# A change to a kernel

A Trainium2 kernel in Tile. Each change is traced through the code before it is run; then its result is given, and at the end why.

## The inputs

From the reference program:

~~~python
kernel_name = 'mk_sandwich_d1_jaxref_r8_e9f66d'
~~~

The reference program's inputs, by name, type and shape:

~~~text
L0_attn_x: float32 [1, 2048, 256]
L0_attn_wq_codes: float32 [256, 2048]
L0_attn_wq_scales: float32 [8, 2048]
L0_attn_bq: float32 [2048]
L0_attn_wk_codes: float32 [256, 2048]
L0_attn_wk_scales: float32 [8, 2048]
L0_attn_bk: float32 [2048]
L0_attn_wv_codes: float32 [256, 2048]
L0_attn_wv_scales: float32 [8, 2048]
L0_attn_bv: float32 [2048]
L0_attn_wo_codes: float32 [2048, 256]
L0_attn_wo_scales: float32 [64, 256]
L0_attn_bo: float32 [256]
L0_ffn_Wr: float32 [256, 8]
L0_ffn_Wg: float32 [8, 256, 176]
L0_ffn_Wu: float32 [8, 256, 176]
L0_ffn_Wd: float32 [8, 176, 256]
~~~

## The kernel

This version passes the check below. Parts that the changes do not touch are left out, as marked.

~~~python
from contextlib import ExitStack
import concourse.bass as bass
import concourse.tile as tile
from concourse import bass_isa, mybir
from concourse.masks import make_identity
from concourse._compat import with_exitstack
F32 = mybir.dt.float32
F32R = mybir.dt.float32r
BF = mybir.dt.bfloat16
HP = mybir.dt.float16
I32 = mybir.dt.int32
U32 = mybir.dt.uint32
AF = mybir.ActivationFunctionType
ALU = mybir.AluOpType
AX = mybir.AxisListType
PSUM = bass.MemoryType.PSUM
DRAM = bass.MemoryType.DRAM
S = 2048
D = 256
NH = 16
F = NH * 128
NT = S // 128
E = 8
I = 176
EI = E * I
NCH = EI // 128
EPS = 1e-5
ISQ = 1.0 / 128.0 ** 0.5
XS = 1024.0
PS = 16384.0
POOL_COLS = 512
@with_exitstack
def sandwich(
    ctx: ExitStack,
    tc: tile.TileContext,
    x: bass.AP,
# ... lines 37 to 46 left out
    wo_scales: bass.AP,
    bo: bass.AP,
    wr: bass.AP,
    wg: bass.AP,
    wu: bass.AP,
    wd: bass.AP,
    sel8: bass.AP,
    out: bass.AP,
):
    nc = tc.nc
    const = ctx.enter_context(tc.tile_pool(name="const", bufs=1))
    dram = ctx.enter_context(tc.tile_pool(name="dram", bufs=1, space=DRAM))
    ot_d = [dram.tile([128, 2, NH, 2, 256], HP, name=f"ot_d{b}") for b in range(4)]
    nhalf = const.tile([128, 4], F32)
    nc.gpsimd.memset(nhalf, -0.5)
    bT = const.tile([128, 3, NH], F32)
    bqs = const.tile([128, 2, NH], F32)
    sig = const.tile([128, 4, 3], F32)
    ssc = const.tile([128, 2], F32)
    sgv = const.tile([128, 1], F32)
    def rstd_of(mv, n, pool):
        v = pool.tile([128, n], F32, name="ln_v")
        nc.vector.tensor_scalar(v, mv[:, :, 1], EPS, None, ALU.add)
        r = pool.tile([128, n], F32, name="ln_r")
        nc.gpsimd.tensor_tensor(r, v, nhalf[:, :n], ALU.pow)
        return r
    manual = ctx.enter_context(tc.manual_schedule())
    ident = const.tile([128, 128], F32)
    iota8 = const.tile([128, 8], F32)
    one3 = const.tile([3, 128], F32)
    bvT = bT[:, 2]
    bv3 = const.tile([128, NH, 3], BF)
    rst = const.tile([128, 2, E], F32)
    rw = const.tile([128, 2, 2, E], F32R)
    res = const.tile([128, 2, NH], F32)
    def tail_consts(i):
        if i == 0:
            nc.sync.dma_start(out=rst, in_=wr.rearrange("(kc p) e -> p kc e", p=128))
            nc.gpsimd.iota(iota8, [[1, 8]], base=0, channel_multiplier=0,
                           allow_small_or_imprecise_dtypes=True)
        else:
            nc.gpsimd.tensor_copy(bv3[:, :, 0], bvT)
            nc.gpsimd.tensor_tensor(res[:, 0], bvT, bv3[:, :, 0], ALU.subtract)
            nc.gpsimd.tensor_copy(bv3[:, :, 1], res[:, 0])
            nc.gpsimd.tensor_tensor(res[:, 1], res[:, 0], bv3[:, :, 1], ALU.subtract)
            nc.gpsimd.tensor_copy(bv3[:, :, 2], res[:, 1])
            nc.gpsimd.tensor_copy(rw[:, 0], rst)
            nc.gpsimd.tensor_tensor(rw[:, 1], rst, rw[:, 0].bitcast(F32), ALU.subtract)
    small = ctx.enter_context(tc.tile_pool(name="small", bufs=4))
    proj_ctx = ExitStack()
    xpool = proj_ctx.enter_context(tc.tile_pool(name="xT", bufs=1, side="right"))
    xnT = xpool.tile([128, NT, 4, 128], HP)
    wpool = proj_ctx.enter_context(tc.tile_pool(name="w", bufs=2, side="right"))
    stage = proj_ctx.enter_context(tc.tile_pool(name="stage", bufs=1, side="right"))
    W = {}
    raw = {}
    def load_w(p, which, piece):
        codes, scales = {
            "q": (wq_codes, wq_scales),
            "k": (wk_codes, wk_scales),
            "v": (wv_codes, wv_scales),
        }[which]
        cols = bass.ts(p, 256)
        if piece == 0:
            raw[(p, which)] = (
                stage.tile([128, 2, 256], F32, name="st_s"),
                stage.tile([128, 2, 256], F32, name="st_c"),
            )
        sc, cd = raw[(p, which)]
# ... lines 116 to 121 left out
        else:
            kc = piece - 4
            nc.gpsimd.dma_start(out=cd[:, kc], in_=codes[bass.ts(kc, 128), cols])
    def weight_steps(h, t):
        if h % 2 == 1:
            v_at, p = 3, (h + 3) // 2
        else:
            v_at, p = None, h // 2 + 1
        if p >= NH // 2:
            return
        if h == 0:
            plan = {
                1: ("v", (0, 1, 2)), 2: ("v", (3, 4, 5)), 14: ("q", (0, 1, 2)),
                15: ("q", (3, 4, 5)),
            }
            plan.update({6 + i: ("k", (i,)) for i in range(6)})
            done = {5: "v", 13: "k"}
        elif v_at is None:
            plan = {i: ("k", (i,)) for i in range(6)}
            plan.update({8 + i: ("q", (i,)) for i in range(6)})
            done = {7: "k", 15: "q"}
        else:
            plan = {v_at + i: ("v", (i,)) for i in range(6)}
            done = {v_at + 7: "v"}
        if h == 1 and t == 1:
            dequant(1, "q")
        if t in plan:
            which, pieces = plan[t]
            for i in pieces:
                load_w(p, which, i)
        if t in done:
            dequant(p, done[t])
    IX = {"q": 0, "k": 1, "v": 2}
    def scale_s(which):
        f = sig[:, 2, IX[which] : IX[which] + 1]
        ps, sc, cd = raw[(0, which)]
        nc.scalar.activation(sc, ps, AF.Copy, scale=f)
        raw[(0, which)] = (sc, cd)
    def dequant(p, which):
        sc, cd = raw.pop((p, which))
        f = sig[:, 2, IX[which] : IX[which] + 1]
        if p > 0:
            nc.gpsimd.tensor_scalar(sc, sc, f, 1.0, ALU.mult, ALU.mult)
        w = wpool.tile([128, 2, 256], BF, name="w" + which)
        nc.gpsimd.tensor_tensor(w, cd, sc, ALU.mult)
        W[(p, which)] = w
    psA = ctx.enter_context(tc.tile_pool(name="psA", bufs=1, space=PSUM))
    psS = ctx.enter_context(tc.tile_pool(name="psS", bufs=3, space=PSUM))
    def s_pair():
        return psS.tile([128, 2, 512], F32, name="s", tag="s", bufs=3)
    kqv = ctx.enter_context(tc.tile_pool(name="kqv", bufs=2))
    soft_ctx, pt_ctx = ExitStack(), ExitStack()
    K = {}
    Q = {}
    V = {}
    pending = []
    def flush():
        while pending:
            pending.pop(0)()
    def proj_psum(tag):
        if tag == "s":
            return s_pair()[:, 0]
        return psA.tile([128, 512], F32, name="pj", tag=tag)
    def proj_qk(which, h, b, tag="pj", wide=None):
        w = W[(h // 2, which)]
        bias = bqs[:, IX[which], h : h + 1]
        ps = proj_psum(tag)
        col = bass.ts(h % 2, 128)
        n = 0
        for kc in range(2):
            for hl in range(2):
                nc.tensor.matmul(
                    ps, w[:, kc, col], xnT[:, 4 * b : 4 * b + 4, hl * 2 + kc, :],
                    start=(n == 0), stop=(n == 3),
                )
                n += 1
        t = kqv.tile([128, 2, 512], HP, name=which + "T", bufs=8 if which == "k" else 2)
        if wide is None:
            nc.scalar.activation(t[:, 0, :], ps, AF.Identity, bias=bias)
            pending.append(lambda: nc.vector.scalar_tensor_tensor(
                t[:, 1, :], ps, bias, t[:, 0, :], ALU.add, ALU.subtract
            ))
        else:
            t32 = wide.tile([128, 512], F32, name="t32")
            nc.scalar.activation(t32, ps, AF.Identity, bias=bias)
            nc.gpsimd.tensor_copy(t[:, 0, :], t32)
            nc.gpsimd.tensor_tensor(t[:, 1, :], t32, t[:, 0, :], ALU.subtract)
        (Q if which == "q" else K)[(h, b)] = t
    def proj_v(p, t0, n, tag="pj", wide=None):
        w = W[(p, "v")]
        ps = proj_psum(tag)
        for j in range(n):
            i = 0
            for kc in range(2):
                for hl in range(2):
                    nc.tensor.matmul(
                        ps[:, bass.ts(j, 256)], xnT[:, t0 + j, hl * 2 + kc, :],
                        w[:, kc, :], start=(i == 0), stop=(i == 3),
                    )
                    i += 1
        if t0 % 4 == 0:
            V[(p, t0 // 4)] = kqv.tile([128, 2, 4, 256], HP, name="v", bufs=8)
        v = V[(p, t0 // 4)]
        sl = slice(t0 % 4, t0 % 4 + n)
        psv = ps[:, : n * 256].rearrange("p (t d) -> p t d", d=256)
        if wide is None:
            nc.scalar.copy(v[:, 0, sl, :], psv)
            pending.append(lambda: nc.vector.tensor_tensor(
                v[:, 1, sl, :], psv, v[:, 0, sl, :], ALU.subtract
            ))
        else:
            t32 = wide.tile([128, 512], F32, name="t32")[:, : n * 256].rearrange(
                "p (t d) -> p t d", d=256
            )
            nc.scalar.copy(t32, psv)
            nc.gpsimd.tensor_copy(v[:, 0, sl, :], t32)
            nc.gpsimd.tensor_tensor(v[:, 1, sl, :], t32, v[:, 0, sl, :], ALU.subtract)
    with tc.tile_pool(name="start", bufs=4) as st:
        xv = x.rearrange("b (c p t) d -> p (b c) t d", p=128, t=4)
        xts = [st.tile([128, 4, D], F32, name="xt") for c in range(4)]
        s8 = st.tile([8, 2, 128], F32, bufs=1)
        smax = st.tile([128, 3, 128], F32, bufs=1)
        b48 = st.tile([48, 128], F32, bufs=1)
        sc8 = st.tile([8, 3, 256], F32, bufs=1)
# ... lines 246 to 257 left out
        for i, (which, codes, scales) in enumerate(
            (("k", wk_codes, wk_scales), ("q", wq_codes, wq_scales), ("v", wv_codes, wv_scales))
        ):
            nc.gpsimd.dma_start(out=sc8[:, i], in_=scales[:, 0:256])
            cd = st.tile([128, 2, 256], F32, name="cd0", bufs=3)
# ... lines 263 to 268 left out
        def scale_bcast(which, ps):
            i, cd = cds[which]
            for kc in range(2):
                nc.tensor.matmul(
                    ps[:, bass.ts(kc, 256)], s8[:, kc], sc8[:, i], start=True, stop=True
                )
            sc = st.tile([128, 2, 256], F32, name="sc0", bufs=3)
            raw[(0, which)] = (ps.rearrange("p (k n) -> p k n", k=2), sc, cd)
        sm = st.tile([128, 8], F32, bufs=1)
        t3 = st.tile([3, 6], F32, bufs=1)
        sgp = {}
        def sig_bias():
            ps = psA.tile([128, 512], F32, name="bps", tag="pj")
            nc.tensor.transpose(ps[:, :48], b48, ident[:48, :48])
            sgp["b"] = ps
        def sig_local():
            ps = sgp["b"][:, :48].rearrange("p (i h) -> p i h", i=3)
            nc.vector.tensor_reduce(
                sm[:, 3:5], ps[:, 0:2], AX.X, ALU.max, apply_absolute_value=True
            )
            nc.vector.scalar_tensor_tensor(
                sm[:, 0:2], sm[:, 3:5], 1.0 / XS, sm[:, 0:2], ALU.mult, ALU.max
            )
            nc.vector.tensor_copy(bT, ps)
        def sig_rows():
            ps = psA.tile([128, 512], F32, name="smt", tag="pj")
            nc.tensor.transpose(ps[:3, :128], sm[:, 0:3], ident)
            sgp["t"] = ps
        def sig_pow():
            nc.vector.tensor_reduce(t3[:, 0:1], sgp["t"][:3, :128], AX.X, ALU.max)
            nc.vector.tensor_scalar(t3[:, 1:2], t3[:, 0:1], 1e-30, None, ALU.max)
            nc.vector.tensor_scalar(
                t3.bitcast(I32)[:, 2:3], t3.bitcast(I32)[:, 1:2], 0x7F800000, None,
                ALU.bitwise_and,
            )
            nc.vector.tensor_scalar(t3[:, 3:6], ident[:3, :3], t3[:, 2:3], None, ALU.mult)
            ps = psA.tile([128, 512], F32, name="sgb", tag="pj")
            nc.tensor.matmul(ps[:, :3], one3, t3[:, 3:6], start=True, stop=True)
            sgp["s"] = ps
        def sig_all():
            nc.vector.tensor_scalar(sig[:, 0], sgp["s"][:, :3], 0.125, None, ALU.mult)
            nc.vector.reciprocal(sig[:, 1], sig[:, 0])
            nc.vector.tensor_scalar(sig[:, 2], sig[:, 1], 1.0 / XS, None, ALU.mult)
        def sig_rest():
            for i in range(2):
                nc.vector.tensor_scalar(
                    bqs[:, i], bT[:, i], sig[:, 1, i : i + 1], None, ALU.mult
                )
            nc.vector.scalar_tensor_tensor(
                ssc[:, 0:1], sig[:, 0, 0:1], ISQ, sig[:, 0, 1:2], ALU.mult, ALU.mult
            )
            nc.vector.tensor_scalar(ssc[:, 1:2], ssc[:, 0:1], -1.0, None, ALU.mult)
        mvs, rs, nbs, xns, xps = {}, {}, {}, {}, {}
        def ln0_stats(c, between=None):
            mvs[c] = st.tile([128, 4, 2], F32, name="mv")
            bs = st.tile([128, 4, 6], F32, name="bs")
# ... lines 325 to 330 left out
            v = st.tile([128, 4], F32, name="v0")
# ... lines 332 to 334 left out
            rs[c] = st.tile([128, 4], F32, name="r0")
            nc.gpsimd.tensor_tensor(rs[c], v, nhalf, ALU.pow)
        def ln0_nb(c):
            nbs[c] = st.tile([128, 4], F32, name="nb0")
            nc.vector.scalar_tensor_tensor(
                nbs[c], mvs[c][:, :, 0], -1.0, rs[c], ALU.mult, ALU.mult
            )
        def ln0_norm(c, eng):
            xns[c] = st.tile([128, 4, D], F32, name="xn", bufs=4)
# ... lines 344 to 355 left out
        def ln0_tr(c):
            xps[c] = s_pair()
            for t in range(4):
                for kc in range(2):
                    nc.tensor.transpose(
                        xps[c][:, kc, bass.ts(t, 128)], xns[c][:, t, bass.ts(kc, 128)], ident
                    )
        def xn_part(c, hl):
            return xnT[:, 4 * c : 4 * c + 4, 2 * hl : 2 * hl + 2, :].rearrange(
                "p t k q -> p k t q"
            )
        def ln0_high(c):
            nc.scalar.copy(
                xn_part(c, 0), xps[c].rearrange("p k (t q) -> p k t q", q=128)
            )
        def ln0_low(c):
            nc.vector.tensor_tensor(
                xn_part(c, 1), xps[c].rearrange("p k (t q) -> p k t q", q=128),
                xn_part(c, 0), ALU.subtract,
            )
# ... lines 376 to 390 left out
        scale_bcast("v", psA.tile([128, 512], F32, name="scv", tag="pv"))
# ... lines 392 to 422 left out
    pt = pt_ctx.enter_context(tc.tile_pool(name="pt", bufs=2, reuse_waits="tile"))
    soft = soft_ctx.enter_context(tc.tile_pool(name="soft", bufs=2, reuse_waits="tile"))
    PT, PTL = {}, {}
    def scores_half(h, t, half, m):
        q = Q[(h, t // 4)]
        qc = bass.ts(t % 4, 128)
# ... lines 429 to 437 left out
        return s
    def negmax(m):
        nc.vector.tensor_scalar(
            m[:, 2:3], m[:, 0:1], m[:, 1:2], ssc[:, 1:2], ALU.max, ALU.mult
        )
    def softmax(pair, m):
        p = soft.tile([128, S], F32, name="p")
        for i, s in enumerate(pair):
            nc.scalar.activation(
                p[:, bass.ts(i, 1024)], s,
                AF.Exp, bias=m[:, 2:3], scale=ssc[:, 0:1], accum_out=m[:, 3 + i : 4 + i],
            )
        return p
    def recip(m):
        nc.vector.tensor_scalar(
            m[:, 5:6], m[:, 3:4], m[:, 4:5], 1.0 / PS, ALU.add, ALU.mult
        )
        nc.vector.reciprocal(m[:, 6:7], m[:, 5:6])
    def high_part(h, t, m, p):
        ph = soft.tile([128, S], HP, name="ph", bufs=3)
        nc.scalar.activation(ph, p, AF.Copy, scale=m[:, 6:7])
        if t % 4 == 0:
            PT[(h, t // 4)] = pt.tile([128, 4, 16, 128], HP, name="pth")
        nc.sync.dma_start_transpose(
            out=PT[(h, t // 4)][:, t % 4], in_=ph
        )
        return ph
    LOW = {}
    def low_half(half, h, t, m, p, ph):
        if half == 0:
            LOW[(h, t)] = soft.tile([128, S], HP, name="pl")
# ... lines 469 to 473 left out
        if half == 1:
            if t % 4 == 0:
                PTL[(h, t // 4)] = pt.tile([128, 4, 16, 128], HP, name="ptl")
            nc.sync.dma_start_transpose(
                out=PTL[(h, t // 4)][:, t % 4], in_=LOW.pop((h, t))
            )
    pvps = {}
    def halves(t):
        return t.rearrange("p (f q) -> p f q", f=2)
    PV_ORDER = [(c, i) for c in range(16) for i in (0, 1)]
    PV_ORDER += [(c, 2) for c in range(16)]
    def pv_part(h, b, e):
        if e == 0:
            pvps[(h, b)] = psA.tile([128, 512], F32, name="pv")
        ps = pvps[(h, b)]
        dc = bass.ts(h % 2, 128)
        for n in range(6 * e, 6 * e + 6):
            c, i = PV_ORDER[n]
            d = (PTL if i == 2 else PT)[(h, b)]
            nc.tensor.matmul(
                ps, V[(h // 2, c // 4)][:, i % 2, c % 4, dc], d[:, :, c, :],
                start=(n == 0), stop=(n == 47),
            )
        if e == 7:
            if (h, b) == (NH - 1, 3):
                o = kqv.tile([128, 2, 2, 256], HP, name="o_last", tag="v", bufs=8)
                ps2 = halves(ps)
                nc.scalar.activation(o[:, :, 0, :], ps2, AF.Copy, scale=1.0 / PS)
                nc.vector.scalar_tensor_tensor(
                    o[:, :, 1, :], ps2, 1.0 / PS, o[:, :, 0, :], ALU.mult, ALU.subtract
                )
            else:
                o = soft.tile([128, 2, 2, 256], HP, name="o", bufs=1)
                t32 = soft.tile([128, 512], F32, name="t32")
                nc.scalar.activation(t32, ps, AF.Copy, scale=1.0 / PS)
                nc.gpsimd.tensor_copy(o[:, :, 0, :], halves(t32))
                nc.gpsimd.tensor_tensor(
                    o[:, :, 1, :], halves(t32), o[:, :, 0, :], ALU.subtract
                )
            nc.gpsimd.dma_start(
                out=ot_d[b][:, :, h].rearrange("p f l q -> p f (l q)"),
                in_=o.rearrange("p f l q -> p f (l q)"),
            )
    QK = {0: ("q", 0, 1), 2: ("k", 1, 0), 4: ("q", 0, 2), 6: ("k", 1, 1),
          8: ("q", 0, 3), 10: ("k", 1, 2), 12: ("q", 1, 0), 14: ("k", 1, 3)}
    def fill(h, t):
        p = h // 2
        if h == 0 and t < 6:
            proj_v(0, 4 + 2 * t, 2, "pv")
        if t in QK:
            kind, dh, b = QK[t]
            if h + dh < NH:
                proj_qk(kind, h + dh, b, wide=soft)
        elif h % 2 == 0:
            if t in (3, 5) and h > 0:
                proj_v(p, 12 + (t - 3) // 2, 1, wide=soft)
            elif t == 7 and h > 0:
                proj_v(p, 14, 2, wide=soft)
            elif t >= 9 and p + 1 < NH // 2:
                proj_v(p + 1, (t - 9) // 2, 1, wide=soft)
        elif p + 1 < NH // 2:
            proj_v(p + 1, 4 + t // 2, 1, wide=soft)
    def pv_unit(u):
        n, e = divmod(u - PVLAG, 8)
        if 0 <= n < 4 * NH:
            pv_part(n // 4, n % 4, e)
    wo = []
    so = wo_scales.rearrange("(h b) n -> b h n", b=4)
    co = wo_codes.rearrange("(h p) n -> p h n", p=128)
    wo_raw = {}
    def load_wo_part(j, part):
        hs = slice(2 * j, 2 * j + 2)
        if part == 0:
            wo_raw[j] = (
                stage.tile([128, 2, D], F32, name="wos", tag="st_s"),
                stage.tile([128, 2, D], F32, name="woc", tag="st_c"),
            )
        sc, cd = wo_raw[j]
        if part < 2:
            for b in (2 * part, 2 * part + 1):
                nc.gpsimd.dma_start(
                    out=sc[32 * b : 32 * b + 32],
                    in_=so[b : b + 1, hs].to_broadcast([32, 2, D]),
                )
        else:
            nc.gpsimd.dma_start(out=cd, in_=co[:, hs])
    def load_wo(j, pool, tags, bufs):
        hs = slice(2 * j, 2 * j + 2)
        sc = pool.tile([128, 2, D], F32, name="wos", tag=tags[0], bufs=bufs)
        for b in range(4):
            nc.scalar.dma_start(
                out=sc[32 * b : 32 * b + 32],
                in_=so[b : b + 1, hs].to_broadcast([32, 2, D]),
            )
        cd = pool.tile([128, 2, D], F32, name="woc", tag=tags[1], bufs=bufs)
        nc.sync.dma_start(out=cd, in_=co[:, hs])
        wo_raw[j] = (sc, cd)
    def dequant_wo(j):
        sc, cd = wo_raw.pop(j)
        if j % 4 == 0:
            wo.append(kqv.tile([128, 8, D], BF, name="wo", tag="v", bufs=8))
        hs = slice(2 * (j % 4), 2 * (j % 4) + 2)
        nc.gpsimd.tensor_tensor(wo[j // 4][:, hs], cd, sc, ALU.mult)
    def bias_row():
        pb = psA.tile([128, 512], F32, name="pb", tag="pj")
        for h in range(NH):
            nc.tensor.matmul(
                pb[:3, :D], bv3[:, h, :], wo[h // 8][:, h % 8, :],
                start=(h == 0), stop=(h == NH - 1),
            )
        b3 = small.tile([3, D], F32, name="b3", bufs=1)
        nc.scalar.copy(b3, pb[:3, :D])
        return b3
    def bias_row2(b3):
        pb2 = psA.tile([128, 512], F32, name="pb2", tag="pj")
        nc.tensor.matmul(pb2[:, :D], one3, b3, start=True, stop=True)
        nc.vector.tensor_tensor(crow, pb2[:, :D], crow, ALU.add)
    def split_piece(dst, stg, on_pool):
        nc.scalar.copy(dst[0], stg)
        eng = nc.gpsimd if on_pool else nc.vector
        eng.tensor_tensor(dst[1], stg, dst[0].bitcast(F32), ALU.subtract)
    gu_raw = {}
    def load_gu(src, i, pool, tag, bufs, eng=None):
        kc, eh = divmod(i, 2)
        stg = pool.tile([128, 4, I], F32, name="gu_raw", tag=tag, bufs=bufs)
        (eng or nc.sync).dma_start(
            out=stg,
            in_=src.rearrange("e (kc p) i -> kc p e i", p=128)[kc][:, 4 * eh : 4 * eh + 4],
        )
        return stg
    def split_gu(dst, i, stg, on_pool):
        kc, eh = divmod(i, 2)
        cs = slice(64 * eh, 64 * eh + 64)
        split_piece(
            (dst[:, 0, kc, :, cs], dst[:, 1, kc, :, cs]),
            stg.rearrange("p e i -> p (e i)").rearrange("p (r c) -> p c r", c=NCH), on_pool,
        )
    OIN = {}
    def load_oi(b, half, j, tag="kT"):
        oi = kqv.tile(
            [128, 4, 2, 256], HP, name="oi", tag=tag, bufs={"kT": 8, "v": 8}[tag]
        )
        nc.sync.dma_start(
            out=oi.rearrange("p h l q -> p (h l q)"),
            in_=ot_d[b][:, half, 4 * j : 4 * j + 4].rearrange("p h l q -> p (h l q)"),
        )
        OIN[(b, half, j)] = oi
    PVLAG = 13
    NS = NH * NT
    prev = None
    gw, crow = None, None
    gst = {}
    WO_LOAD = (0, 2, 4, 6, 8)
    WG_LOAD = (7, 9, 10, 11)
    def late(t):
        nonlocal gw, crow
        if t in WO_LOAD:
            load_wo(3 + WO_LOAD.index(t), kqv, ("kT", "kT"), 8)
        if t - 1 in WO_LOAD:
            dequant_wo(3 + WO_LOAD.index(t - 1))
        if t == 13:
            bias_row2(gst.pop("b3"))
        if t == 12:
            gst["b3"] = bias_row()
        if t == 9:
            proj_ctx.close()
            rp = ctx.enter_context(tc.tile_pool(name="gw", bufs=1, side="right"))
            gw = rp.tile([128, 2, 2, NCH, 128], F32R)
            crow = rp.tile([128, D], F32)
            nc.sync.dma_start(out=crow, in_=bo.partition_broadcast(128))
        if 10 <= t < 14:
            split_gu(gw, t - 10, gst.pop(t - 10), True)
        if t in WG_LOAD:
            i = WG_LOAD.index(t)
            gst[i] = load_gu(wg, i, kqv, "kT", 8)
        if t == 9:
            load_oi(0, 1, 0, "v")
        if 11 <= t < 15:
            load_oi(0, 0, t - 11)
    X1 = {}
    XV = x.rearrange("b (c p t) d -> p (b c) t d", p=128, t=4)
    defer = False
    prev2 = None
    for g in range(NS + 2):
        h, t = divmod(g, NT)
        live = g < NS
        if live:
            m = small.tile([128, 8], F32, name="m", bufs=6)
            s0 = scores_half(h, t, 0, m)
            if g == 0:
                proj_v(0, 0, 2)
                proj_v(0, 2, 2, "pv")
        if g == NS:
            load_oi(0, 1, 1)
            load_oi(0, 1, 2)
            load_oi(0, 1, 3)
        if prev is not None:
            recip(prev[2])
        if prev2 is not None:
            low_half(1, *prev2)
        flush()
        if defer:
            pv_unit(2 * g - 1)
            defer = False
        pv_unit(2 * g)
        if prev is not None:
            prev = (*prev, high_part(*prev))
        if live:
            s1 = scores_half(h, t, 1, m)
            negmax(m)
            p = softmax((s0, s1), m)
        if prev is not None:
            low_half(0, *prev)
        prev2 = prev
        first = live and (2 * g + 1 - PVLAG) % 8 == 0
        if not first:
            pv_unit(2 * g + 1)
        if live:
            fill(h, t)
        if first and h == NH - 1:
            defer = True
        elif first:
            pv_unit(2 * g + 1)
        if live:
            prev = (h, t, m, p)
        else:
            prev = None
        if live:
            weight_steps(h, t)
        if h == 0 and t in (8, 9):
            tail_consts(t - 8)
        if h == NH - 2 and t in (8, 12):
            dequant_wo(t // 4 - 2)
        if h == NH - 1 and t == 0:
            dequant_wo(2)
        if h == NH - 2 and t >= 4 and t % 4 < 3:
            load_wo_part(t // 4 - 1, t % 4)
        if h == NH - 1:
            late(t)
        if g == NS:
            X1[0] = kqv.tile([128, 4, D], F32, name="x1_0", tag="kT", bufs=8)
            nc.sync.dma_start(out=X1[0], in_=XV[:, 0])
    UEND = 2 * (NS + 2)
    AT, MV, XT, CT = {}, {}, {}, {}
    OPS = {}
    def aux_psum(shape, dtype, name, tag):
        if tag == "s":
            return psS.tile(shape, dtype, name=name + "_s", tag="s", bufs=3)
        return psA.tile(shape, dtype, name=name, tag=tag)
    def op_mm(b, half, js, tag="pj"):
        if js[0] == 0:
            if half == 0:
                AT[b] = uwp.tile([128, 4, D], F32, name="at", bufs=2)
                MV[b] = small.tile([128, 4, 2], F32, name="mv")
            OPS[(b, half)] = aux_psum([128, 2, D], F32, "op", tag)
        ps = OPS[(b, half)]
        for j in js:
            oi = OIN.pop((b, half, j))
            for t in range(2):
                for hh in range(4):
                    for hl in range(2):
                        nc.tensor.matmul(
                            ps[:, t], oi[:, hh, hl, bass.ts(t, 128)],
                            wo[j // 2][:, 4 * (j % 2) + hh, :],
                            start=(j == 0 and t == 0 and hh == 0 and hl == 0),
                            stop=(j == 3 and t == 1 and hh == 3 and hl == 1),
                        )
        if js[-1] == 3:
            at = AT[b]
            tt = slice(2 * half, 2 * half + 2)
            nc.vector.scalar_tensor_tensor(
                at[:, tt], ps, sig[:, 0, 2:3],
                crow.unsqueeze(1).to_broadcast([128, 2, D]), ALU.mult, ALU.add,
            )
            stats(at, MV[b], 2 * half, 2 * half + 2)
    def op_pass(b, half, tag="pj"):
        op_mm(b, half, (0, 1, 2, 3), tag)
    def stats(src, mv, t0, t1):
        bs = small.tile([128, 4, 6], F32, name="bs")
        for t in range(t0, t1):
            nc.vector.bn_stats(bs[:, t], src[:, t, :])
        for t in range(t0, t1):
            nc.vector.bn_aggr(mv[:, t, :], bs[:, t])
    def norm(dst, src, mv, r):
        for t in range(4):
            nc.vector.tensor_scalar(
                dst[:, t, :], src[:, t, :], mv[:, t, 0:1], r[:, t : t + 1],
                ALU.subtract, ALU.mult,
            )
    R1, R2, MV2 = {}, {}, {}
    def ln_a(b):
        R1[b] = rstd_of(MV[b], 4, small)
    def ln_b1(b):
        norm(AT[b], AT[b], MV[b], R1[b])
        nc.vector.tensor_tensor(X1[b], AT[b], X1[b], ALU.add)
    def ln_b2(b):
        MV2[b] = small.tile([128, 4, 2], F32, name="mv2")
        stats(X1[b], MV2[b], 0, 4)
        R2[b] = rstd_of(MV2[b], 4, small)
    def ln_c(b):
        norm(AT[b], X1[b], MV2[b], R2[b])
    def tr(b, kc, tag="pj"):
        xn = AT[b]
        if kc == 0 and b == 0:
            XT[b] = [
                kqv.tile([128, 2, 512], F32R, name="xT0", tag="v", bufs=8)
                for _ in range(2)
            ]
        elif kc == 0:
            xt = tl.tile([128, 2, 2, 512], F32R, name="xT", bufs=2)
            XT[b] = [xt[:, 0], xt[:, 1]]
        xh, xl = XT[b]
        ps = aux_psum([128, 512], F32, "trp", tag)
        for t in range(4):
            nc.tensor.transpose(ps[:, bass.ts(t, 128)], xn[:, t, bass.ts(kc, 128)], ident)
        nc.scalar.copy(xh[:, kc], ps)
        nc.vector.tensor_tensor(xl[:, kc], ps, xh[:, kc].bitcast(F32), ALU.subtract)
    LGT, LG, CW = {}, {}, {}
    def router_a(b, tag="pj"):
        xT = XT[b]
        ps = aux_psum([8, 512], F32, "rp", tag)
        n = 0
        for kc in range(2):
            for a, w in ((0, 0), (1, 0), (0, 1)):
                nc.tensor.matmul(
                    ps, rw[:, w, kc, :], xT[a][:, kc, :], start=(n == 0), stop=(n == 5)
                )
                n += 1
        if b == 0:
            LGT[b] = kqv.tile([8, 512], F32, name="lgT0", tag="v", bufs=8)
        else:
            LGT[b] = tl.tile([8, 512], F32, name="lgT", tag="sg", bufs=3)
        nc.scalar.copy(LGT[b], ps)
    def router_b(b, tag="pj"):
        ps = aux_psum([128, 4, 8], F32, "lgp", tag)
        for t in range(4):
            nc.tensor.transpose(ps[:, t], LGT[b][:, bass.ts(t, 128)], ident[:8, :8])
        lg = small.tile([128, 4, 8], F32, name="lg", bufs=1)
        nc.vector.tensor_copy(lg, ps)
        mx = small.tile([128, 4, 8], F32, name="mx", bufs=1)
        ix = small.tile([128, 4, 8], U32, name="ix", bufs=1)
        for t in range(4):
            nc.vector.max(mx[:, t, :], lg[:, t, :])
        for t in range(4):
            nc.vector.max_index(ix[:, t, :], mx[:, t, :], lg[:, t, :])
        d12 = small.tile([128, 4, 2], F32, name="d12", bufs=1)
        nc.vector.tensor_tensor(d12[:, :, 0], mx[:, :, 0], mx[:, :, 1], ALU.subtract)
        nc.vector.tensor_tensor(d12[:, :, 1], mx[:, :, 1], mx[:, :, 0], ALU.subtract)
        w12 = small.tile([128, 4, 2], F32, name="w12", bufs=1)
        nc.scalar.activation(w12, d12, AF.Sigmoid)
        ixf = small.tile([128, 4, 2], F32, name="ixf", bufs=1)
        nc.vector.tensor_copy(ixf, ix[:, :, 0:2])
        LG[b] = (ixf, w12)
    def router_c(b):
        ixf, w12 = LG.pop(b)
        cw = small.tile([128, 2, 4, 8], F32, name="cw", bufs=1)
        sh = [128, 2, 4, 8]
        io = iota8.unsqueeze(1).unsqueeze(1).to_broadcast(sh)
        nc.vector.tensor_tensor(
            cw, io, ixf.rearrange("p t j -> p j t").unsqueeze(3).to_broadcast(sh),
            ALU.is_equal,
        )
        nc.vector.tensor_tensor(
            cw, cw, w12.rearrange("p t j -> p j t").unsqueeze(3).to_broadcast(sh), ALU.mult
        )
        cx = tl.tile([128, 4, 8, 16], F32, name="cx", tag="sg", bufs=3)
        sx = [128, 4, 8, 16]
        nc.vector.tensor_tensor(
            cx, cw[:, 0].unsqueeze(3).to_broadcast(sx), cw[:, 1].unsqueeze(3).to_broadcast(sx),
            ALU.add,
        )
        CW[b] = cx
    CU = {}
    def router_d(b, tag="pj"):
        cx = CW.pop(b)
        pc = aux_psum([128, 512], F32, "pct", tag)
        for t in range(4):
            nc.tensor.transpose(
                pc[:, bass.ts(t, 128)], cx[:, t].rearrange("p e r -> p (e r)"), ident
            )
        CU[b] = tl.tile([128, 512], F32, name="cu", bufs=2)
        nc.scalar.copy(CU[b], pc)
    HS, DPS = {}, {}
    def gate_up(b, c):
        xT = XT[b]
        ps = psS.tile([128, 2, 512], F32, name="gup", tag="s", bufs=3)
# ... lines 860 to 868 left out
        sg = tl.tile([128, 512], F32, name="sg", bufs=3)
        cu = CU[b]
        cg = tl.tile([128, 512], F32, name="cg", bufs=2)
        hh = tl.tile([128, 2, 512], F32R, name="hh", bufs=3)
        ends = b == 3 and c >= NCH - 2
        parts = 2 if b == 3 and c == NCH - 1 else 1
        def low(f):
            fs = bass.ts(f, 512 // parts)
            nc.scalar.copy(hh[:, 0, fs], sg[:, fs])
            (nc.vector if ends else nc.gpsimd).tensor_tensor(
                hh[:, 1, fs], sg[:, fs], hh[:, 0, fs].bitcast(F32), ALU.subtract
            )
# ... lines 881 to 890 left out
    def down(b, c):
        hh = HS.pop((b, c))
        if c == 0:
            two = psS.tile([128, 4, D], F32, name="dps", tag="s", bufs=3)
            one = psA.tile([128, 2, D], F32, name="dpa", tag="pj") if b == 3 else two
# ... lines 896 to 905 left out
    YT = {}
    def fin0(b):
        y = kqv.tile([128, 4, D], F32, name="y", tag="v", bufs=8)
        nc.scalar.copy(y, DPS.pop(b)[1])
        YT[b] = y
    MV3, R3 = {}, {}
    def fin1(b):
        MV3[b] = small.tile([128, 4, 2], F32, name="mv3")
        stats(YT[b], MV3[b], 0, 4)
        R3[b] = rstd_of(MV3[b], 4, small)
    def fin2(b):
        y = YT[b]
        norm(y, y, MV3[b], R3[b])
        nc.vector.tensor_tensor(y, y, X1[b], ALU.add)
        nc.sync.dma_start(
            out=OV[:, b], in_=y
        )
    def loads(b, n=8):
        for i in range(n):
            load_oi(b, i // 4, i % 4)
    def fin_last(b):
        y = kqv.tile([128, 4, D], F32, name="y", tag="v", bufs=8)
        mv = small.tile([128, 4, 2], F32, name="mv3")
        r = []
        for half, dps in enumerate(DPS[b]):
            t0 = 2 * half
            stats(dps, mv, t0, t0 + 2)
            r.append(rstd_of(mv[:, t0 : t0 + 2], 2, small))
        nb = small.tile([128, 2], F32, name="nb", bufs=1)
        for t in range(2):
            nc.vector.tensor_scalar(
                y[:, t, :], DPS[b][0][:, t, :], mv[:, t, 0:1], r[0][:, t : t + 1],
                ALU.subtract, ALU.mult,
            )
        nc.vector.scalar_tensor_tensor(
            nb, mv[:, 2:4, 0], -1.0, r[1], ALU.mult, ALU.mult
        )
        for t in range(2):
# ... lines 944 to 946 left out
            )
        for half in range(2):
            ts_ = slice(2 * half, 2 * half + 2)
            nc.vector.tensor_tensor(y[:, ts_], y[:, ts_], X1[b][:, ts_], ALU.add)
            nc.sync.dma_start(out=OV[:, b, ts_], in_=y[:, ts_])
    OV = out.rearrange("b (c p t) d -> p (b c) t d", p=128, t=4)
    pv_unit(UEND)
    soft_ctx.close()
    nc.scalar.activation(sgv, ssc[:, 0:1], AF.Sigmoid)
    uwp = ctx.enter_context(tc.tile_pool(name="uw", bufs=1, side="right", reuse_waits="tile"))
    ust = [load_gu(wu, i, uwp, "raw", 2) for i in range(2)]
    uw = uwp.tile([128, 2, 2, NCH, 128], F32R)
    for j in range(4):
        load_oi(1, 0, j)
    op_pass(0, 0, "s")
    op_pass(0, 1, "s")
    ln_a(0)
    ln_b1(0)
    ln_b2(0)
    pv_unit(UEND + 1)
    pv_unit(UEND + 2)
    pv_unit(UEND + 3)
    pv_unit(UEND + 4)
    op_mm(1, 0, (0, 1), "s")
    pv_unit(UEND + 5)
    pv_unit(UEND + 6)
    pv_unit(UEND + 7)
    ln_c(0)
    for i in range(2):
        split_gu(uw, i, ust[i], True)
        ust.append(load_gu(wu, i + 2, uwp, "raw", 2))
    for j in range(4):
        load_oi(1, 1, j)
    tr(0, 0, "s")
    tr(0, 1, "s")
    pv_unit(UEND + 8)
    router_a(0, "s")
    op_mm(1, 0, (2,), "s")
    router_b(0, "s")
    for i in range(2, 4):
        split_gu(uw, i, ust[i], True)
    pt_ctx.close()
    tl = ctx.enter_context(tc.tile_pool(name="tl", bufs=1, reuse_waits="tile"))
    dw = tl.tile([128, 2, NCH, D], F32R)
    dsrc = wd.rearrange("e i d -> (e i) d").rearrange("(p c) d -> p c d", c=NCH)
    def load_d(c0):
        stg = uwp.tile([128, 4, D], F32, name="draw", tag="raw", bufs=2)
        c1 = min(c0 + 4, NCH)
        nc.sync.dma_start(out=stg[:, : c1 - c0], in_=dsrc[:, c0:c1])
        return stg, c0, c1
    def split_d(stg, c0, c1):
        split_piece((dw[:, 0, c0:c1], dw[:, 1, c0:c1]), stg[:, : c1 - c0], True)
    def load_x1(b):
        if b == 1:
            X1[b] = kqv.tile([128, 4, D], F32, name="x1_1", tag="v", bufs=8)
        else:
            X1[b] = tl.tile([128, 4, D], F32, name=f"x1_{b}")
        nc.sync.dma_start(out=X1[b], in_=XV[:, b])
    load_x1(1)
    d0 = load_d(0)
    router_c(0)
    op_mm(1, 0, (3,), "s")
    router_d(0, "s")
    d1 = load_d(4)
    split_d(*d0)
    split_d(*d1)
    op_mm(1, 1, (0, 1, 2, 3), "s")
    ln_a(1)
    d2 = load_d(8)
    PREP = {
# ... lines 1017 to 1024 left out
    PREP2 = {
        5: [lambda b: op_pass(b, 0)],
        7: [lambda b: op_pass(b, 1)],
        8: [ln_a],
        9: [ln_b1],
        10: [ln_b2],
    }
    FIRST = {
        0: [lambda: ln_b1(1)],
        1: [lambda: ln_b2(1)],
        2: [lambda: ln_c(1), lambda: split_d(*d2), lambda: load_x1(2)],
        3: [lambda: op_pass(2, 0, "pv")],
        5: [lambda: tr(1, 0), lambda: op_pass(2, 1, "pv"), lambda: loads(3, 7)],
        6: [lambda: tr(1, 1)],
        7: [lambda: router_a(1)],
# ... lines 1040 to 1043 left out
    FIN = {2: fin1, 3: fin2}
    loads(2)
    for q in range(4 * NCH + 2):
        b, c = divmod(q, NCH)
        if b < 4:
            gate_up(b, c)
        if q >= 2:
            pb, pc_ = divmod(q - 2, NCH)
            down(pb, pc_)
            if pc_ == NCH - 1 and pb < 3:
                fin0(pb)
        if b == 0:
            for f in FIRST.get(c, []):
                f()
        elif b < 3:
# ... lines 1059 to 1069 left out
_INS = [
# ... lines 1071 to 1076 left out
def kernel(**inputs):
# ... lines 1078 to 1082 left out
    def add(name, a):
        a = np.ascontiguousarray(a)
        arrays[name] = a
        args.append(
            nc.dram_tensor(name, a.shape, mybir.dt.from_np(a.dtype), kind="ExternalInput").ap()
        )
# ... lines 1089 to 1095 left out
    args.append(nc.dram_tensor("out_0", (1, S, D), F32, kind="ExternalOutput").ap())
# ... lines 1097 to 1101 left out
~~~

## The check

Each version is built for the chip and then run in the instruction-level simulator with its race detector on. The run must end, and the outputs must be finite and agree with the reference within bounds. A version can fail by a data race, a semaphore race, a deadlock, NaN or inf, wrong values, a read of memory that it has not written, or a refusal by the build. The simulator fills memory that was never written with NaN and refuses most reads of bytes that still belong to an earlier tile. Tile gives a tile its slot at its first write; tiles of one tag take their slots in the order in which the code first writes them, while other ready work may be reordered; a deadlock over slots is found when the kernel is built.

## Change 1, to the kernel above

~~~diff
--- before.py
+++ after.py
@@ -57,6 +57,7 @@
     const = ctx.enter_context(tc.tile_pool(name="const", bufs=1))
     dram = ctx.enter_context(tc.tile_pool(name="dram", bufs=1, space=DRAM))
     ot_d = [dram.tile([128, 2, NH, 2, 256], HP, name=f"ot_d{b}") for b in range(4)]
+    wo_d = dram.tile([128, NH, D], BF, name="wo_d")
     nhalf = const.tile([128, 4], F32)
     nc.gpsimd.memset(nhalf, -0.5)
     bT = const.tile([128, 3, NH], F32)
@@ -182,7 +183,7 @@
         if tag == "s":
             return s_pair()[:, 0]
         return psA.tile([128, 512], F32, name="pj", tag=tag)
-    def proj_qk(which, h, b, tag="pj", wide=None):
+    def proj_qk(which, h, b, tag="pj", wide=None, slot=None):
         w = W[(h // 2, which)]
         bias = bqs[:, IX[which], h : h + 1]
         ps = proj_psum(tag)
@@ -195,7 +196,10 @@
                     start=(n == 0), stop=(n == 3),
                 )
                 n += 1
-        t = kqv.tile([128, 2, 512], HP, name=which + "T", bufs=8 if which == "k" else 2)
+        if slot is None:
+            t = kqv.tile([128, 2, 512], HP, name=which + "T", bufs=8 if which == "k" else 2)
+        else:
+            t = kqv.tile([128, 2, 512], HP, name="qT_l", tag=slot, bufs=8)
         if wide is None:
             nc.scalar.activation(t[:, 0, :], ps, AF.Identity, bias=bias)
             pending.append(lambda: nc.vector.scalar_tensor_tensor(
@@ -520,7 +524,10 @@
         p = h // 2
         if h == 0 and t < 6:
             proj_v(0, 4 + 2 * t, 2, "pv")
-        if t in QK:
+        if h == NH - 1:
+            if t < 3:
+                proj_qk("q", h, t + 1, wide=soft, slot="kT" if t > 0 else None)
+        elif t in QK:
             kind, dh, b = QK[t]
             if h + dh < NH:
                 proj_qk(kind, h + dh, b, wide=soft)
@@ -549,31 +556,39 @@
                 stage.tile([128, 2, D], F32, name="woc", tag="st_c"),
             )
         sc, cd = wo_raw[j]
-        if part < 2:
-            for b in (2 * part, 2 * part + 1):
-                nc.gpsimd.dma_start(
-                    out=sc[32 * b : 32 * b + 32],
-                    in_=so[b : b + 1, hs].to_broadcast([32, 2, D]),
-                )
+        if part < 4:
+            nc.gpsimd.dma_start(
+                out=sc[32 * part : 32 * part + 32],
+                in_=so[part : part + 1, hs].to_broadcast([32, 2, D]),
+            )
         else:
             nc.gpsimd.dma_start(out=cd, in_=co[:, hs])
-    def load_wo(j, pool, tags, bufs):
-        hs = slice(2 * j, 2 * j + 2)
-        sc = pool.tile([128, 2, D], F32, name="wos", tag=tags[0], bufs=bufs)
-        for b in range(4):
-            nc.scalar.dma_start(
-                out=sc[32 * b : 32 * b + 32],
-                in_=so[b : b + 1, hs].to_broadcast([32, 2, D]),
-            )
-        cd = pool.tile([128, 2, D], F32, name="woc", tag=tags[1], bufs=bufs)
-        nc.sync.dma_start(out=cd, in_=co[:, hs])
-        wo_raw[j] = (sc, cd)
     def dequant_wo(j):
         sc, cd = wo_raw.pop(j)
-        if j % 4 == 0:
+        w = stage.tile([128, 2, D], BF, name="wob")
+        nc.gpsimd.tensor_tensor(w, cd, sc, ALU.mult)
+        nc.gpsimd.dma_start(out=wo_d[:, 2 * j : 2 * j + 2], in_=w)
+    def wo_steps(h, t):
+        if h % 2 == 0 or h >= NH - 1:
+            return
+        if h < NH - 3:
+            plan = {11: (0, 1), 12: (2, 3), 13: (4,)}
+            j, done = h // 2, 15
+        elif t < 8:
+            plan = {i: (i,) for i in range(5)}
+            j, done = 6, 7
+        else:
+            plan = {8 + i: (i,) for i in range(5)}
+            j, done = 7, 15
+        for part in plan.get(t, ()):
+            load_wo_part(j, part)
+        if t == done:
+            dequant_wo(j)
+    def load_wo(q):
+        if q % 2 == 0:
             wo.append(kqv.tile([128, 8, D], BF, name="wo", tag="v", bufs=8))
-        hs = slice(2 * (j % 4), 2 * (j % 4) + 2)
-        nc.gpsimd.tensor_tensor(wo[j // 4][:, hs], cd, sc, ALU.mult)
+        hs = slice(4 * (q % 2), 4 * (q % 2) + 4)
+        nc.gpsimd.dma_start(out=wo[q // 2][:, hs], in_=wo_d[:, 4 * q : 4 * q + 4])
     def bias_row():
         pb = psA.tile([128, 512], F32, name="pb", tag="pj")
         for h in range(NH):
@@ -587,7 +602,7 @@
     def bias_row2(b3):
         pb2 = psA.tile([128, 512], F32, name="pb2", tag="pj")
         nc.tensor.matmul(pb2[:, :D], one3, b3, start=True, stop=True)
-        nc.vector.tensor_tensor(crow, pb2[:, :D], crow, ALU.add)
+        nc.vector.tensor_copy(crow, pb2[:, :D])
     def split_piece(dst, stg, on_pool):
         nc.scalar.copy(dst[0], stg)
         eng = nc.gpsimd if on_pool else nc.vector
@@ -609,11 +624,11 @@
             stg.rearrange("p e i -> p (e i)").rearrange("p (r c) -> p c r", c=NCH), on_pool,
         )
     OIN = {}
-    def load_oi(b, half, j, tag="kT"):
+    def load_oi(b, half, j, tag="kT", eng=None):
         oi = kqv.tile(
             [128, 4, 2, 256], HP, name="oi", tag=tag, bufs={"kT": 8, "v": 8}[tag]
         )
-        nc.sync.dma_start(
+        (eng or nc.sync).dma_start(
             out=oi.rearrange("p h l q -> p (h l q)"),
             in_=ot_d[b][:, half, 4 * j : 4 * j + 4].rearrange("p h l q -> p (h l q)"),
         )
@@ -621,35 +636,93 @@
     PVLAG = 13
     NS = NH * NT
     prev = None
-    gw, crow = None, None
+    gw, crow, brow = None, None, None
     gst = {}
-    WO_LOAD = (0, 2, 4, 6, 8)
-    WG_LOAD = (7, 9, 10, 11)
+    AT, MV, XT, CT = {}, {}, {}, {}
+    OPS = {}
+    def aux_psum(shape, dtype, name, tag):
+        if tag == "s":
+            return psS.tile(shape, dtype, name=name + "_s", tag="s", bufs=3)
+        return psA.tile(shape, dtype, name=name, tag=tag)
+    def op_mm(b, half, js, tag="pj"):
+        if js[0] == 0:
+            if half == 0:
+                if b == 0:
+                    AT[b] = kqv.tile([128, 4, D], F32, name="at0", tag="kT", bufs=8)
+                else:
+                    AT[b] = uwp.tile([128, 4, D], F32, name="at", bufs=2)
+                MV[b] = small.tile([128, 4, 2], F32, name="mv")
+            OPS[(b, half)] = aux_psum([128, 2, D], F32, "op", tag)
+        ps = OPS[(b, half)]
+        for j in js:
+            oi = OIN.pop((b, half, j))
+            for t in range(2):
+                for hh in range(4):
+                    for hl in range(2):
+                        nc.tensor.matmul(
+                            ps[:, t], oi[:, hh, hl, bass.ts(t, 128)],
+                            wo[j // 2][:, 4 * (j % 2) + hh, :],
+                            start=(j == 0 and t == 0 and hh == 0 and hl == 0),
+                            stop=(j == 3 and t == 1 and hh == 3 and hl == 1),
+                        )
+        if js[-1] == 3:
+            at = AT[b]
+            tt = slice(2 * half, 2 * half + 2)
+            nc.vector.scalar_tensor_tensor(
+                at[:, tt], ps, sig[:, 0, 2:3],
+                crow.unsqueeze(1).to_broadcast([128, 2, D]), ALU.mult, ALU.add,
+            )
+            stats(at, MV[b], 2 * half, 2 * half + 2)
+    def op_pass(b, half, tag="pj"):
+        op_mm(b, half, (0, 1, 2, 3), tag)
+    def stats(src, mv, t0, t1):
+        bs = small.tile([128, 4, 6], F32, name="bs")
+        for t in range(t0, t1):
+            nc.vector.bn_stats(bs[:, t], src[:, t, :])
+        for t in range(t0, t1):
+            nc.vector.bn_aggr(mv[:, t, :], bs[:, t])
+    def norm(dst, src, mv, r):
+        for t in range(4):
+            nc.vector.tensor_scalar(
+                dst[:, t, :], src[:, t, :], mv[:, t, 0:1], r[:, t : t + 1],
+                ALU.subtract, ALU.mult,
+            )
+    GW_LOAD = {1: (0, "kT"), 4: (1, "v"), 5: (2, "v"), 6: (3, "kT")}
+    GW_SPLIT = {4: 0, 6: 1, 8: 2, 10: 3}
+    OI_LOAD = {
+        0: (0, 2, "kT"), 7: (1, 0, "kT"), 9: (1, 1, "v"), 11: (1, 2, "v"),
+        12: (0, 3, "kT"), 13: (1, 3, "kT"),
+    }
+    OI_USE = {3: (0, (0,)), 4: (0, (1,)), 5: (0, (2,)), 13: (0, (3,)), 14: (1, (0, 1)),
+              15: (1, (2, 3))}
+    def early(t):
+        if 7 <= t < 11:
+            load_wo(t - 7)
+        if t in (12, 14):
+            load_oi(0, 0, t // 2 - 6, "v", nc.gpsimd)
+        if t == 14:
+            gst["b3"] = bias_row()
     def late(t):
-        nonlocal gw, crow
-        if t in WO_LOAD:
-            load_wo(3 + WO_LOAD.index(t), kqv, ("kT", "kT"), 8)
-        if t - 1 in WO_LOAD:
-            dequant_wo(3 + WO_LOAD.index(t - 1))
-        if t == 13:
-            bias_row2(gst.pop("b3"))
-        if t == 12:
-            gst["b3"] = bias_row()
-        if t == 9:
+        nonlocal gw, crow, brow
+        if t == 3:
             proj_ctx.close()
             rp = ctx.enter_context(tc.tile_pool(name="gw", bufs=1, side="right"))
             gw = rp.tile([128, 2, 2, NCH, 128], F32R)
             crow = rp.tile([128, D], F32)
-            nc.sync.dma_start(out=crow, in_=bo.partition_broadcast(128))
-        if 10 <= t < 14:
-            split_gu(gw, t - 10, gst.pop(t - 10), True)
-        if t in WG_LOAD:
-            i = WG_LOAD.index(t)
-            gst[i] = load_gu(wg, i, kqv, "kT", 8)
-        if t == 9:
-            load_oi(0, 1, 0, "v")
-        if 11 <= t < 15:
-            load_oi(0, 0, t - 11)
+            brow = rp.tile([128, D], F32)
+            nc.gpsimd.dma_start(out=brow, in_=bo.partition_broadcast(128))
+            bias_row2(gst.pop("b3"))
+        if t in OI_USE:
+            op_mm(0, *OI_USE[t])
+        if t == 6:
+            nc.gpsimd.tensor_tensor(crow, crow, brow, ALU.add)
+        if t in GW_SPLIT:
+            split_gu(gw, GW_SPLIT[t], gst.pop(GW_SPLIT[t]), True)
+        if t in GW_LOAD:
+            i, tag = GW_LOAD[t]
+            gst[i] = load_gu(wg, i, kqv, tag, 8, nc.gpsimd)
+        if t in OI_LOAD:
+            load_oi(0, *OI_LOAD[t], nc.gpsimd)
     X1 = {}
     XV = x.rearrange("b (c p t) d -> p (b c) t d", p=128, t=4)
     defer = False
@@ -663,10 +736,6 @@
             if g == 0:
                 proj_v(0, 0, 2)
                 proj_v(0, 2, 2, "pv")
-        if g == NS:
-            load_oi(0, 1, 1)
-            load_oi(0, 1, 2)
-            load_oi(0, 1, 3)
         if prev is not None:
             recip(prev[2])
         if prev2 is not None:
@@ -702,64 +771,17 @@
             weight_steps(h, t)
         if h == 0 and t in (8, 9):
             tail_consts(t - 8)
-        if h == NH - 2 and t in (8, 12):
-            dequant_wo(t // 4 - 2)
-        if h == NH - 1 and t == 0:
-            dequant_wo(2)
-        if h == NH - 2 and t >= 4 and t % 4 < 3:
-            load_wo_part(t // 4 - 1, t % 4)
+        if live:
+            wo_steps(h, t)
+        if h == NH - 2:
+            early(t)
         if h == NH - 1:
             late(t)
         if g == NS:
             X1[0] = kqv.tile([128, 4, D], F32, name="x1_0", tag="kT", bufs=8)
-            nc.sync.dma_start(out=X1[0], in_=XV[:, 0])
+            nc.gpsimd.dma_start(out=X1[0], in_=XV[:, 0])
+            load_oi(1, 0, 0, "kT", nc.gpsimd)
     UEND = 2 * (NS + 2)
-    AT, MV, XT, CT = {}, {}, {}, {}
-    OPS = {}
-    def aux_psum(shape, dtype, name, tag):
-        if tag == "s":
-            return psS.tile(shape, dtype, name=name + "_s", tag="s", bufs=3)
-        return psA.tile(shape, dtype, name=name, tag=tag)
-    def op_mm(b, half, js, tag="pj"):
-        if js[0] == 0:
-            if half == 0:
-                AT[b] = uwp.tile([128, 4, D], F32, name="at", bufs=2)
-                MV[b] = small.tile([128, 4, 2], F32, name="mv")
-            OPS[(b, half)] = aux_psum([128, 2, D], F32, "op", tag)
-        ps = OPS[(b, half)]
-        for j in js:
-            oi = OIN.pop((b, half, j))
-            for t in range(2):
-                for hh in range(4):
-                    for hl in range(2):
-                        nc.tensor.matmul(
-                            ps[:, t], oi[:, hh, hl, bass.ts(t, 128)],
-                            wo[j // 2][:, 4 * (j % 2) + hh, :],
-                            start=(j == 0 and t == 0 and hh == 0 and hl == 0),
-                            stop=(j == 3 and t == 1 and hh == 3 and hl == 1),
-                        )
-        if js[-1] == 3:
-            at = AT[b]
-            tt = slice(2 * half, 2 * half + 2)
-            nc.vector.scalar_tensor_tensor(
-                at[:, tt], ps, sig[:, 0, 2:3],
-                crow.unsqueeze(1).to_broadcast([128, 2, D]), ALU.mult, ALU.add,
-            )
-            stats(at, MV[b], 2 * half, 2 * half + 2)
-    def op_pass(b, half, tag="pj"):
-        op_mm(b, half, (0, 1, 2, 3), tag)
-    def stats(src, mv, t0, t1):
-        bs = small.tile([128, 4, 6], F32, name="bs")
-        for t in range(t0, t1):
-            nc.vector.bn_stats(bs[:, t], src[:, t, :])
-        for t in range(t0, t1):
-            nc.vector.bn_aggr(mv[:, t, :], bs[:, t])
-    def norm(dst, src, mv, r):
-        for t in range(4):
-            nc.vector.tensor_scalar(
-                dst[:, t, :], src[:, t, :], mv[:, t, 0:1], r[:, t : t + 1],
-                ALU.subtract, ALU.mult,
-            )
     R1, R2, MV2 = {}, {}, {}
     def ln_a(b):
         R1[b] = rstd_of(MV[b], 4, small)
@@ -956,21 +978,17 @@
     uwp = ctx.enter_context(tc.tile_pool(name="uw", bufs=1, side="right", reuse_waits="tile"))
     ust = [load_gu(wu, i, uwp, "raw", 2) for i in range(2)]
     uw = uwp.tile([128, 2, 2, NCH, 128], F32R)
-    for j in range(4):
+    for j in range(1, 4):
         load_oi(1, 0, j)
-    op_pass(0, 0, "s")
-    op_pass(0, 1, "s")
     ln_a(0)
     ln_b1(0)
     ln_b2(0)
-    pv_unit(UEND + 1)
-    pv_unit(UEND + 2)
-    pv_unit(UEND + 3)
-    pv_unit(UEND + 4)
     op_mm(1, 0, (0, 1), "s")
-    pv_unit(UEND + 5)
-    pv_unit(UEND + 6)
-    pv_unit(UEND + 7)
+    for e in range(1, 5):
+        pv_unit(UEND + e)
+    op_mm(1, 0, (2, 3), "s")
+    for e in range(5, 8):
+        pv_unit(UEND + e)
     ln_c(0)
     for i in range(2):
         split_gu(uw, i, ust[i], True)
@@ -981,7 +999,6 @@
     tr(0, 1, "s")
     pv_unit(UEND + 8)
     router_a(0, "s")
-    op_mm(1, 0, (2,), "s")
     router_b(0, "s")
     for i in range(2, 4):
         split_gu(uw, i, ust[i], True)
@@ -1005,7 +1022,6 @@
     load_x1(1)
     d0 = load_d(0)
     router_c(0)
-    op_mm(1, 0, (3,), "s")
     router_d(0, "s")
     d1 = load_d(4)
     split_d(*d0)
~~~

### Trace

1. Hunks in order.
 - New DRAM tile `wo_d` [128, 16, 256] BF.
 - `proj_qk` gains `slot`, so a q tile can sit in tag "kT".
 - `fill`: at h=15, q projections run at t=0,1,2.
 - `load_wo_part`: five parts. `dequant_wo` writes `stage` tile "wob" and stores it to `wo_d`. `wo_steps` schedules this and `load_wo(q)` reads it back.
 - `bias_row2`: copy into `crow`; `brow` is added later on gpsimd.
 - `load_oi`: optional engine.
 - `op_mm` and helpers move above the loop, with `AT[0]` in "kT".
 - New tables, `early` and `late`; `proj_ctx.close()` moves from t=9 to t=3.
 - Tail: block 0's `op_pass` calls go, and `op_mm(1, 0, ...)` moves earlier.

2. Is every byte of `wo_d` written before it is read? For h=1,3,...,11, j=h//2 gives 0..5, dequantised at t=15. At h=13, j=6 finishes at t=7 and j=7 at t=15. Each store covers heads 2j and 2j+1, so heads 0..15 are complete. `load_wo(0..3)` runs at h=14, t=7..10 and covers 4q..4q+3. The Trainium skill's DMA page says one queue does not order a dependent DMA and that a completion wait is needed. Both sides are accesses to one tracked DRAM tile, so Tile issues that wait.

3. Do the "st_s"/"st_c" slots (one each) collide? At odd h the v pieces load at t=3..8 and `dequant` is at t=10; wo parts load at 11..13 and are consumed at 15. The next k load is at even h, t=0. At h=1 the q weights are consumed at t=1. At h=13, p=8 makes `weight_steps` return, leaving both slots to j=6, then j=7. All five parts fill `sc` (32·part rows, four times) and `cd` before the multiply.

4. Space during the loop, bytes per partition.
 - const about 1952, small about 3008.
 - kqv 8·4096 + 8·4096 + 2·2048 = 69632.
 - pt 4·16384 = 65536.
 - soft 16384+12288+8192+2048+4096 = 43008.
 - right side: xnT 16384, w 6144, stage 2·2048+1024 = 5120, total 27648.
 
 The sum is 210784 against about 208 KiB.

5. Space in the tail.
 - tl: dw 22528, x1_2/x1_3 8192, xT 16384, sg 6144, cu 4096, cg 4096, hh 12288 = 73728.
 - gw pool 22528+1024+1024 = 24576.
 - uwp 22528+8192+8192 = 38912.
 
 With kqv and 4960 for const and small: 211808, leaving about 1,000. Unprinted lines of `gate_up` and `down` could hold a tile; the printed lines fit.

6. "kT", 8 slots, at h=15. K(15,0..3) hold four through t=15; K(14,·) were last read at h=14, t=15.
 - t=0: oi(0,0,2), 5 live.
 - t=1: Q(15,2), then gst[0], 7.
 - t=2: Q(15,3), 8.
 - t=4: gst[0] split, 7. t=5: oi(0,0,2) consumed, 6.
 - t=6: gst[3], 7. t=7: oi(0,1,0), 8.
 - t=10: gst[3] split, 7. Q(15,2) is last read at t=11, 6.
 - t=12: oi(0,0,3), 7.
 - t=13: does "at0" exceed 8? Its `tile()` call is at t=3, but its first write is after j=3 at t=13: 7. The matmuls before it release oi(0,0,3), so oi(0,1,3) brings 8.
 
 At g=NS the K tiles are gone. No wait depends on later code.

7. "qT", 2 slots: Q(15,0) from h=14, t=12 and Q(14,3). Q(15,1) at h=15, t=0 takes the latter's slot, after its last scores. Each q block is ready before t=4, 8 and 12.

8. "v", 8 slots. V(6,·) are read until unit (13,3,e=7): u=55·8+7+13=460, g=230, h=14, t=6. At t=7 four V(7,·) remain; wo takes two by t=9; oi(0,0,0) and oi(0,0,1) at t=12 and 14 make 8. These go at h=15, t=3 and t=4, in `OI_USE` before `GW_LOAD` runs. gst[1], gst[2] make 8 at t=5, and are split at 6 and 8. oi(0,1,1) at 9 and oi(0,1,2) at 11 make 8, consumed at 14 and 15. In the tail V7×4 + wo×2 + xT0×2 = 8. "o_last" then needs a slot; V(7,0) and V(7,1) were last read by earlier or preceding matmuls of that head.

9. Are the attention outputs in `ot_d[0]` complete before their load? Head 15, b=0 is n=60, with units 493..500; unit 500 runs at g=250, t=10. oi(0,0,3) loads at t=12 and oi(0,1,3) at t=13. For j=0..2 the heads are at most 11. For block 1, n=61 ends at unit 508, g=254, before the post-loop load of oi(1,0,3). Every `OIN.pop` key has a load earlier.

10. PSUM "pj", one bank. `bias_row` takes it at h=14, t=14, after the k projection, and its scalar copy releases it. Projections follow at t=0..2, then `bias_row2`, then `op_mm(0,0)`, which keeps the bank from t=3 to t=13. Does anything else request it between? `fill` at h=15 does nothing from t=3, and pv uses "pv". The half-1 group starts at t=14 after the vector evacuation. The PSUM page says a second start in a bank clears an open group's bits; no other group enters this one, and its only start is at j=0, t=0, hh=0, hl=0.

11. `crow`: written from `pb2` at t=3, `brow` loaded at t=3, added at t=6, first used at t=13. The gpsimd add has SBUF operands only, which is legal, and the sum equals the old one. `b3` is written at h=14.

12. Closing the right pools at t=3: the last `xnT` read is the t=2 projection, as `fill` precedes `late`, and the last "wob" store is at h=13. `gw` is first written at t=4, under Tile's tracked reuse. gw loads and splits pair as 1→4, 4→6, 5→8, 6→10, each after its load.

13. Tail "kT": at0, x1_0 and oi(1,0,0..3) are 6. `op_mm(1, 0, (0, 1))` and `(2, 3)` free four before oi(1,1,·) load. at0 ends with `tr(0, 1)`, ahead of `loads(2)`. With x1_0 live, the eighth of those loads waits for an `oi` of block 2 to be consumed by `op_pass(2, 0, "pv")` at c=3. The sync DMAs queued behind it (`load_x1(2)`, block 3's loads) feed only later work, so no cycle forms. `MV[0]` is complete at t=15, before `ln_a(0)`.

14. No fault follows from the printed lines. The riskiest new access is the write of "at0" into a full "kT" at t=13, closed by Q(15,2)'s last read at t=11 and gst[3]'s split at t=10. The remaining doubt is the about 1,000 spare bytes in the tail. The forecast is a pass.

Verdict before the run: it passes the check (chance of passing: 80 in 100).

### Result

The version passed the check.

## Why change 1 passed

A near version deadlocked:

~~~text
DeadlockException: Deadlock detected!
Tile pb2_13918 (needed by I-13919, InstMatmult from kernel.py::604) is waiting for a slot of tag 'pj' of pool 'psA' (bufs=1); all of that tag's slots are held by op_13735.
If the tiles on a line above must be live at the same time, raise bufs= for their tag or give some of them another tag.
  line 1111, in kernel: with tile.TileContext(nc) as tc:
~~~

From that version to this one:

~~~diff
--- before.py
+++ after.py
@@ -603,5 +603,5 @@
         pb2 = psA.tile([128, 512], F32, name="pb2", tag="pj")
         nc.tensor.matmul(pb2[:, :D], one3, b3, start=True, stop=True)
-        nc.vector.tensor_tensor(crow, pb2[:, :D], crow, ALU.add)
+        nc.vector.tensor_copy(crow, pb2[:, :D])
     def split_piece(dst, stg, on_pool):
         nc.scalar.copy(dst[0], stg)
@@ -637,5 +637,5 @@
     NS = NH * NT
     prev = None
-    gw, crow = None, None
+    gw, crow, brow = None, None, None
     gst = {}
     AT, MV, XT, CT = {}, {}, {}, {}
@@ -704,5 +704,5 @@
             gst["b3"] = bias_row()
     def late(t):
-        nonlocal gw, crow
+        nonlocal gw, crow, brow
         if t == 3:
             proj_ctx.close()
@@ -710,9 +710,11 @@
             gw = rp.tile([128, 2, 2, NCH, 128], F32R)
             crow = rp.tile([128, D], F32)
-            nc.gpsimd.dma_start(out=crow, in_=bo.partition_broadcast(128))
+            brow = rp.tile([128, D], F32)
+            nc.gpsimd.dma_start(out=brow, in_=bo.partition_broadcast(128))
+            bias_row2(gst.pop("b3"))
         if t in OI_USE:
             op_mm(0, *OI_USE[t])
         if t == 6:
-            bias_row2(gst.pop("b3"))
+            nc.gpsimd.tensor_tensor(crow, crow, brow, ALU.add)
         if t in GW_SPLIT:
             split_gu(gw, GW_SPLIT[t], gst.pop(GW_SPLIT[t]), True)
~~~

The tightest place is tag "pj": `psA` gives it one slot. `op_mm(0, 0, (0,))` takes it at h=15, t=3. That tile is released only after j=3 at t=13, when `nc.vector.scalar_tensor_tensor` reads it.

Any other "pj" tile first written between those points needs a slot that only a later evacuation frees, and tiles of one tag are first written in code order. That evacuation also reads `crow`, which `bias_row2` writes.

In this version `bias_row2(gst.pop("b3"))` stands at t=3, before `if t in OI_USE:`. `pb2` is written and copied out first, then `op` takes the slot. `fill` projects only for t < 3 at h=15, so nothing else asks for "pj" before t=14.

The near version called `bias_row2` at t=6. Its message says `pb2_13918` waits for 'pj', held by `op_13735`. That holder is block 0, half 0, the only `op` tile that the code writes before t=6; its matmuls begin at t=3.

The early call reads no bias load: `nc.vector.tensor_copy(crow, pb2[:, :D])` fills `crow`, and `nc.gpsimd.tensor_tensor(crow, crow, brow, ALU.add)` at t=6 completes it, ahead of its first use at t=13.

The deciding rule, slots given at first write in code order with a deadlock found at build, comes from the stated check and the message. The build that deadlocked gave no program.

The trace in hindsight. The forecast was right. Step 10 decided it: it placed `bias_row2` before `op_mm(0,0)`, gave that tile the bank from t=3 to t=13, and asked whether anything requests it between, which is exactly the near version's fault.

Step 14 is false in "into a full "kT" at t=13". Six slots are held just before that write: four K tiles, Q(15,3) and oi(0,1,0), since the j=3 matmuls before it release oi(0,0,3). "at0" is the seventh.

The byte sums, recounted, stand: 210784 in the loop and 211808 in the tail, about 1,000 spare. Both rest on left-out lines holding no further tile. The pass settles that doubt for the build, and the slot order of "v" and "kT" too; it does not settle the chip.

To carry over. When an accumulation is spread over several loop trips in a one-slot PSUM tag, list every other tile of that tag between its first matmul and its evacuation, and check that none is first written there, above all one that the evacuation itself depends on.
